# A change to a kernel

A Trainium2 kernel in raw Bass. Each change is traced through the code before it is run; then its result is given, and at the end why.

## The inputs

The reference program's inputs, by name, type and shape:

~~~text
x: float32 [64, 64, 1024]
cond_512: float32 [64, 128]
L0_cond_weights: float32 [4, 64, 64, 3]
L0_cond_biases: float32 [4, 64]
L0_cond_mod_w: float32 [4, 64, 128]
L0_cond_mod_b: float32 [4, 64]
L1_cond_weights: float32 [4, 64, 64, 3]
L1_cond_biases: float32 [4, 64]
L1_cond_mod_w: float32 [4, 64, 128]
L1_cond_mod_b: float32 [4, 64]
L2_cond_weights: float32 [4, 64, 64, 3]
L2_cond_biases: float32 [4, 64]
L2_cond_mod_w: float32 [4, 64, 128]
L2_cond_mod_b: float32 [4, 64]
L3_cond_weights: float32 [4, 64, 64, 3]
L3_cond_biases: float32 [4, 64]
L3_cond_mod_w: float32 [4, 64, 128]
L3_cond_mod_b: float32 [4, 64]
~~~

## The kernel

This version passes the check below.

~~~python
from contextlib import ExitStack
import numpy as np
import concourse.bass as bass
from concourse import mybir
F32 = mybir.dt.float32
F32R = mybir.dt.float32r
ALU = mybir.AluOpType
ACT = mybir.ActivationFunctionType
IDENT = ACT.Identity
NB, C, L, SD = 64, 64, 1024, 128
NBLK, NLAY, K = 4, 4, 3
NL = NBLK * NLAY
SCALE = 1.0 / float(np.sqrt(C * K ** 2))
EPS = 1e-8
M = L // 2
XW = M + 1
ZPAD = 2
GS = 8
NG = NB // GS
NR = 3
QS = 4
STEPS = [(2 * (p // (2 * NBLK)) + p % 2, (p // 2) % NBLK) for p in range(NG * NBLK)]
NS = len(STEPS)
NN = NS * GS
NQ = NN // QS
V_LEAD, G_LEAD = 6, 4
EDGE_SLOTS = (3, 4, 6, 7)
SETUP_SLOTS = {0: (0,), 1: (1,), 2: (2,), 3: ("newton",), 4: ("tables",), 5: (3,), 6: ("R0",), 7: ("R1",), 8: (4,),
               9: ("R2",), 10: ("R3",)}
NJ = 7
ALLBLUR = [1, 6, 15, 20, 15, 6, 1]
ZP, OP, VG, EP = 0, 2, 4, 6
def blur_table():
    t = np.zeros((2 * C, NJ * K), np.float32)
    for half in range(2):
        for j in range(NJ):
            for c in range(K):
                i = 2 * j - 8 - half + 4 + c
                if -6 <= 2 * j - 8 - half <= 2 and 0 <= i < 7:
                    t[half * C:(half + 1) * C, j * K + c] = ALLBLUR[i] / 32.0
    return t
def build(nc, x, style, weights, biases, mod_w, mod_b, ident_d, coef_d, out):
    ctx = ExitStack()
    with ctx:
        def sb(name, shape, dt=F32):
            return ctx.enter_context(nc.sbuf_tensor(name, shape, dt))
        def sem(name):
            return ctx.enter_context(nc.semaphore(name))
        ps = ctx.enter_context(nc.psum_tensor("ps", [128, 8, 512], F32))
        wT = sb("wT", [128, NL, K, C])
        w1nat = sb("w1nat", [C, NBLK, C * K])
        w0f = sb("w0f", [128, NBLK, 4, C])
        w3f = sb("w3f", [128, NBLK, 2, C])
        w2l = sb("w2l", [128, NBLK, 4, C])
        rh = sb("rh", [128, NBLK, NJ, C], F32R)
        rl = sb("rl", [128, NBLK, NJ, C], F32R)
        names = ["S0", "T1", "bz", "E1", "E2", "D3", "ub", "sbb", "c3"]
        tab = {n: sb(f"t_{n}", [128, NBLK, NB]) for n in names}
        Bk = sb("Bk", [128, NBLK + 1, NB])
        nBk = sb("nBk", [128, NBLK + 1, NB])
        X = sb("X", [128, NR * GS, XW])
        raw = [sb(f"raw{i}", [128, 2 * XW]) for i in range(2)]
        ot = [sb(f"ot{i}", [128, L]) for i in range(2)]
        xh = [sb(f"xh{i}", [128, XW + 1], F32R) for i in range(2)]
        xl = [sb(f"xl{i}", [128, XW + 1], F32R) for i in range(2)]
        zh = [sb(f"zh{i}", [128, M + 4], F32R) for i in range(2)]
        zl = [sb(f"zl{i}", [128, M + 4], F32R) for i in range(2)]
        w0q = sb("w0q", [128, QS, 4 * C])
        w0h = [sb(f"w0h{i}", [128, QS, 4 * C], F32R) for i in range(2)]
        w0l = [sb(f"w0l{i}", [128, QS, 4 * C], F32R) for i in range(2)]
        w3q = sb("w3q", [128, 2, QS, C])
        vf = sb("vf", [128, 3, QS, C])
        vh = sb("vh", [128, 3, QS, C], F32R)
        vl = sb("vl", [128, 3, QS, C], F32R)
        gp = sb("gp", [128, QS, 8, C])
        gh = [sb(f"gh{i}", [128, QS, 8, C], F32R) for i in range(2)]
        gl = [sb(f"gl{i}", [128, QS, 8, C], F32R) for i in range(2)]
        xe = sb("xe", [C, GS, 2, 7])
        ze = sb("ze", [C, GS, 2, 7])
        ue = sb("ue", [C, GS, 2, 13])
        b1 = sb("b1", [C, GS, 2, 9])
        b2 = sb("b2", [C, GS, 2, 8])
        ye = sb("ye", [C, GS, 2, 8])
        se = sb("se", [C, GS, 2, 8])
        ve = sb("ve", [C, GS, 2, 5])
        oe = sb("oe", [128, GS, 2, 2])
        en = sb("en", [128, 2, GS, 2])
        def xcols(lo, n):
            return X[:, 2 * GS:3 * GS, :].rearrange("p s m -> p (s m)")[:, lo:lo + n]
        LC = NLAY * C
        wnat = xcols(0, NL * C * K)[0:C].rearrange("p (l w) -> p l w", l=NL)
        wsq = xcols(0, LC * K)[C:128].rearrange("p (l t c) -> p l t c", l=NLAY, t=K)
        wsum = wsq[:, :, 0, :]
        ssq = xcols(LC * K, LC)[C:128].rearrange("p (l b) -> p l b", l=NLAY)
        sall, dall, var, tmp = (xcols(NL * C * K + i * LC, LC).rearrange("p (l b) -> p l b", l=NLAY) for i in range(4))
        mwn = ot[0][:, :].rearrange("p (l d) -> p l d", l=NL // 2)
        mwT = ot[0][:, :].rearrange("p (l c) -> p l c", l=NL)
        rf = [ot[1][:, i * NJ * C:(i + 1) * NJ * C].rearrange("p (j c) -> p j c", j=NJ) for i in range(2)]
        ident = ot[1][:, 2 * NJ * C:2 * NJ * C + 128]
        style_n = ot[1][0:NB, 0:SD]
        vecn = ot[1][0:2 * NL, SD:SD + C]
        misc = sb("misc", [128, 2 * NB + 2 * NL + NJ * K])
        styleT = misc[:, 0:NB]
        beta = misc[:, NB:2 * NB]
        vec = misc[:, 2 * NB:2 * NB + 2 * NL]
        coef = misc[:, 2 * NB + 2 * NL:2 * NB + 2 * NL + NJ * K]
        bv = xcols(LC * K + LC, 2 * NB)[C:128].rearrange("p (i b) -> p i b", i=2)
        s = {n: sem(f"s_{n}") for n in [
            "c_small",
            "tr0", "vec",
            "tr", "wT", "Sp", "sq", "Dp", "var", "rcp", "sqrt", "bp1", "bv1", "bv2", "bp2", "tabs", "w03",
            "rt", "wl", "dve_set", "z0",
            "xcopy", "xhi", "xlo", "conv0", "zhi", "zlo", "convg", "xnew",
            "w3q", "w0q", "w0h", "w0l", "V", "vf", "vh", "vl", "G", "gp", "gh", "gl",
            "xe", "zE", "zv", "ze", "uE", "uv", "ye", "sE", "sv", "ve", "oE", "ov", "en", "eap",
            "xb", "oed", "chv", "chp", "cha"]}
        s_w = [sem(f"s_w{k}") for k in range(NBLK)]
        s_raw = [sem(f"s_raw{i}") for i in range(2)]
        s_out = [sem(f"s_out{i}") for i in range(2)]
        def where(n):
            st, i = divmod(n, GS)
            g, k = STEPS[st]
            return st, k, g * GS + i, (g % NR) * GS + i
        def nth(b, k):
            g, i = divmod(b, GS)
            return STEPS.index((g, k)) * GS + i
        def loads_at(n):
            st, i = divmod(n, GS)
            if st + 2 < NS and STEPS[st + 2][1] == 0 and STEPS[st + 2][0] >= 2:
                return STEPS[st + 2][0] * GS + i
            return None
        def v_at(n):
            q, i = divmod(n + V_LEAD, QS)
            return q if i == 0 and 0 <= q < NQ else None
        def g_at(n):
            q, i = divmod(n + G_LEAD, QS)
            return q if i == 0 and 0 <= q < NQ else None
        def edge_at(n):
            st, i = divmod(n, GS)
            if -4 <= n < 0:
                return 0, n + 4
            return (st + 1, EDGE_SLOTS.index(i)) if n >= 0 and i in EDGE_SLOTS and st + 1 < NS else (None, None)
        def setup_at(n):
            if n == -5:
                return 0, (3, 4)
            k, i = n // (2 * GS) + 1, n % (2 * GS)
            return (k, SETUP_SLOTS.get(i, ())) if 0 <= n and k < NBLK else (None, ())
        FIRST = -V_LEAD
        block = ctx.enter_context(nc.Block())
        @block.sync
        def _(sp):
            def load(b):
                r = raw[b % 2]
                if b >= 2:
                    sp.wait_ge(s["xcopy"], b - 1)
                else:
                    sp.wait_ge(s["z0"], 1)
                sp.dma_start(r[0:C, 1:L + 1], x[b]).then_inc(s_raw[b % 2], 16)
                sp.dma_start(r[C:128, 0:L], x[b]).then_inc(s_raw[b % 2], 16)
            def store(j):
                n = nth(2 * j + 1, NBLK - 1)
                sp.wait_ge(s["xnew"], n + 1)
                sp.wait_ge(s["oed"], 2 * j + 2)
                sp.dma_start(out[2 * j:2 * j + 2].rearrange("b c t -> (b c) t"), ot[j % 2][:, :]) \
                    .then_inc(s_out[j % 2], 16)
            sp.dma_start(ident, ident_d).then_inc(s["c_small"], 16)
            sp.dma_start(style_n, style).then_inc(s["c_small"], 16)
            for k in range(NBLK):
                sp.dma_start(vecn[4 * k:4 * k + 4, :], mod_b[k]).then_inc(s["c_small"], 16)
                sp.dma_start(vecn[NL + 4 * k:NL + 4 * k + 4, :], biases[k]).then_inc(s["c_small"], 16)
            sp.dma_start(coef, coef_d).then_inc(s["c_small"], 16)
            for b in range(2 * GS):
                load(b)
            for n in range(NN + 1):
                if n < NN and loads_at(n) is not None:
                    load(loads_at(n))
                if n >= 1 and n % 2 == 0 and where(n - 1)[1] == NBLK - 1:
                    store(where(n - 1)[2] // 2)
            for i in range(2):
                sp.wait_ge(s_out[i], 16 * (NB // 4))
        @block.tensor
        def _(pe):
            fl = ps[:, EP:EP + 2, :].rearrange("p k n -> p (k n)")
            def twice(at, n, a, b, first=True, last=True):
                for h in range(2):
                    m = pe.matmul(fl[h * C:(h + 1) * C, at:at + n], a, b, start=first, stop=last, skip_group_check=True)
                return m
            def setup(k, stage):
                if stage == 0:
                    pe.wait_ge(s_w[k], 48)
                    if k >= 1:
                        pe.wait_ge(s["ov"], 2 * k - 1)
                    for j in range(2):
                        pe.transpose(fl[:, j * 128:j * 128 + 128], mwn[:, 2 * k + j, :], ident)
                    for l in range(NLAY):
                        w = wnat[:, 4 * k + l, :].rearrange("p (i t) -> p i t", t=K)
                        for t in range(K):
                            a = 4 * C + (l * K + t) * C
                            m = twice(a, C, w[:, :, t], ident[0:C, 0:C])
                    m.then_inc(s["tr"], 1)
                elif stage == 1:
                    pe.wait_ge(s["wT"], k + 1)
                    for l in range(NLAY):
                        m = twice(l * NB, NB, mwT[:, 4 * k + l, :], styleT)
                    m.then_inc(s["Sp"], 1)
                elif stage == 2:
                    pe.wait_ge(s["sq"], k + 1)
                    for l in range(NLAY):
                        m = twice(512 + l * NB, NB, wsum[:, l, :], ssq[:, l, :])
                    m.then_inc(s["Dp"], 1)
                elif stage == 3:
                    pe.wait_ge(s["bv1"], k + 1)
                    for t in range(K):
                        m = pe.matmul(fl[C:128, 0:NB], wT[C:128, 4 * k + 2, t, :], bv[:, 0, :],
                                      start=(t == 0), stop=(t == K - 1), skip_group_check=True)
                    m.then_inc(s["bp1"], 1)
                else:
                    pe.wait_ge(s["bv2"], k + 1)
                    if k >= 1:
                        pe.wait_ge(s["ov"], 2 * k)
                    for t in range(K):
                        m = twice(512, NB, wT[C:128, 4 * k + 3, t, :], bv[:, 1, :], t == 0, t == K - 1)
                    m.then_inc(s["bp2"], 1)
            pe.wait_ge(s["c_small"], (3 + 2 * NBLK) * 16)
            pe.transpose(ps[:, 0, 0:NB], style_n, ident[0:NB, 0:NB])
            for h in range(2):
                m = pe.matmul(ps[h * C:(h + 1) * C, 0, NB:NB + 2 * NL], vecn, ident[0:2 * NL, 0:2 * NL],
                              start=True, stop=True, skip_group_check=True)
            m.then_inc(s["tr0"], 1)
            for stage in range(3):
                if stage == 1:
                    pe.wait_ge(s["vec"], 1)
                setup(0, stage)
            pe.wait_ge(s["z0"], 3)
            def products(out_ap, ah, al, bh, bl, first, last):
                pe.matmul(out_ap, ah, bh, start=first, stop=False, skip_group_check=True)
                pe.matmul(out_ap, ah, bl, start=False, stop=False, skip_group_check=True)
                return pe.matmul(out_ap, al, bh, start=False, stop=last, skip_group_check=True)
            def conv0(n):
                q, i, b = n // QS, n % QS, n % 2
                pe.wait_ge(s["xlo"], n + 1)
                if i == 0:
                    pe.wait_ge(s["w0l"], q + 1)
                if n >= 2:
                    pe.wait_ge(s["zlo"], n - 1)
                for d in range(2):
                    w = slice(d * 128, d * 128 + 128)
                    m = products(ps[:, ZP + b, :], w0h[q % 2][:, i, w], w0l[q % 2][:, i, w],
                                 xh[b][:, d:d + M], xl[b][:, d:d + M], d == 0, d == 1)
                m.then_inc(s["conv0"], 1)
            def convg(n):
                q, i, b = n // QS, n % QS, n % 2
                pe.wait_ge(s["zlo"], n + 1)
                if i % 2 == 0:
                    pe.wait_ge(s["gl"], 2 * q + 1 + i // 2)
                if n >= 2:
                    pe.wait_ge(s["xnew"], n - 1)
                for j, d in enumerate((1, 0, -1, -2)):
                    c = slice(ZPAD + d, ZPAD + d + M)
                    m = products(ps[:, OP + b, :], gh[q % 2][:, i, 2 * j:2 * j + 2, :], gl[q % 2][:, i, 2 * j:2 * j + 2, :],
                                 zh[b][:, c], zl[b][:, c], j == 0, j == 3)
                m.then_inc(s["convg"], 1)
            def v_products(q):
                k = STEPS[q * QS // GS][1]
                pe.wait_ge(s["w3q"], q + 1)
                pe.wait_ge(s["wl"], k + 1)
                if q >= 1:
                    pe.wait_ge(s["gp"], q)
                a = ps[:, VG, :].rearrange("p (o s c) -> p o s c", o=2, s=QS)
                l0, l2 = w2l[:, k, 0:2, :], w2l[:, k, 2:4, :]
                pe.matmul(a, l0, w3q[:, :, :, :], start=True, stop=False, skip_group_check=True)
                pe.matmul(a[:, 1], l2, w3q[:, 0, :, :], start=False, stop=True, skip_group_check=True)
                pe.matmul(ps[:, VG + 1, 0:QS * C].rearrange("p (s c) -> p s c", s=QS), l2, w3q[:, 1, :, :],
                          start=True, stop=True, skip_group_check=True).then_inc(s["V"], 1)
            def g_products(q):
                k = STEPS[q * QS // GS][1]
                pe.wait_ge(s["vl"], q + 1)
                pe.wait_ge(s["rt"], k + 1)
                seen = set()
                for jw in range(NJ - 1):
                    for sg in range(4):
                        for o in range(3):
                            if 4 * sg - 2 * o - 6 != 2 * jw - 8:
                                continue
                            sr = 3 - sg
                            bank, at = VG + sr // 2, (sr % 2) * QS * C
                            m = products(ps[:, bank, at:at + QS * C],
                                         rh[:, k, jw:jw + 2, :], rl[:, k, jw:jw + 2, :],
                                         vh[:, o, :, :], vl[:, o, :, :],
                                         bank not in seen, False)
                            seen.add(bank)
                m.then_inc(s["G"], 1)
            def edge(st, stage):
                k = STEPS[st][1]
                bank = EP + stage % 2
                started = min(NBLK, (st - 1) // 2 + 2)
                if stage < 3:
                    pe.wait_ge(s[("sq", "tabs" if st % 2 == 0 else "var", "bv2")[stage]], started)
                base = ps[0:C, bank, :]
                if stage == 0:
                    pe.wait_ge(s["xe"], st + 1)
                    o = base[:, 0:GS * 10].rearrange("p (s e t) -> p s e t", s=GS, e=2)
                    for t in range(K):
                        m = pe.matmul(o, wT[0:C, 4 * k, t, :], xe[:, :, :, t:t + 5], start=(t == 0), stop=(t == K - 1),
                                      skip_group_check=True)
                    m.then_inc(s["zE"], 1)
                elif stage == 1:
                    pe.wait_ge(s["ze"], st + 1)
                    even = base[:, 0:GS * 12].rearrange("p (s e t) -> p s e t", s=GS, e=2)
                    odd = base[:, GS * 12:GS * 22].rearrange("p (s e t) -> p s e t", s=GS, e=2)
                    w1 = w1nat[:, k, :].rearrange("p (i t) -> p i t", t=K)
                    pe.matmul(even, w1[:, :, 0], ze[:, :, :, 1:7], start=True, stop=False, skip_group_check=True)
                    pe.matmul(even, w1[:, :, 2], ze[:, :, :, 0:6], start=False, stop=True, skip_group_check=True)
                    pe.matmul(odd, w1[:, :, 1], ze[:, :, :, 1:6], start=False, stop=True,
                              skip_group_check=True).then_inc(s["uE"], 1)
                elif stage == 2:
                    pe.wait_ge(s["ye"], st + 1)
                    o = base[:, 0:GS * 12].rearrange("p (s e t) -> p s e t", s=GS, e=2)
                    for t in range(K):
                        m = pe.matmul(o, wT[0:C, 4 * k + 2, t, :], ye[:, :, :, t:t + 6], start=(t == 0),
                                      stop=(t == K - 1), skip_group_check=True)
                    m.then_inc(s["sE"], 1)
                else:
                    pe.wait_ge(s["ve"], st + 1)
                    for h in range(2):
                        o = ps[h * C:(h + 1) * C, bank, 0:GS * 4].rearrange("p (s e t) -> p s e t", s=GS, e=2)
                        for t in range(K):
                            m = pe.matmul(o, wT[0:C, 4 * k + 3, t, :], ve[:, :, :, t:t + 3:2], start=(t == 0),
                                          stop=(t == K - 1), skip_group_check=True)
                    m.then_inc(s["oE"], 1)
            for n in range(FIRST, NN):
                if 0 <= n + 1 < NN:
                    conv0(n + 1)
                k, stages = setup_at(n)
                for stage in stages:
                    if stage in range(5):
                        setup(k, stage)
                if g_at(n) is not None:
                    g_products(g_at(n))
                st, stage = edge_at(n)
                if st is not None and stage < 3:
                    edge(st, stage)
                if n >= 0:
                    convg(n)
                if st is not None and stage == 3:
                    edge(st, stage)
                if v_at(n) is not None:
                    v_products(v_at(n))
        @block.scalar
        def _(act):
            for k in range(NBLK):
                act.dma_start(mwn[:, 2 * k:2 * k + 2, :],
                              mod_w[k].rearrange("(a l) c d -> (l c) a d", l=2)).then_inc(s_w[k], 16)
                act.dma_start(wnat[:, 4 * k:4 * k + 4, :],
                              weights[k].rearrange("l o i t -> o l (i t)")).then_inc(s_w[k], 16)
                act.dma_start(w1nat[:, k, :], weights[k][1].rearrange("o i t -> o (i t)")).then_inc(s_w[k], 16)
            fl = ps[:, EP:EP + 2, :].rearrange("p k n -> p (k n)")
            def xcopy(b):
                act.wait_ge(s_raw[b % 2], 32 * (b // 2 + 1))
                if b >= NR * GS:
                    act.wait_ge(s["xnew"], nth(b - NR * GS, NBLK - 1) + 1)
                    act.wait_ge(s["eap"], nth(b - NR * GS, NBLK - 1) // GS)
                sl = (b // GS % NR) * GS + b % GS
                act.activation(X[:, sl, :], raw[b % 2][:, 0:2 * XW:2], ACT.Copy).then_inc(s["xcopy"], 1)
            def setup(k, stage):
                if stage == 0:
                    act.wait_ge(s["tr"], k + 1)
                    act.activation(mwT[:, 4 * k:4 * k + 4, :].rearrange("p l c -> p (l c)"), fl[:, 0:4 * C], ACT.Copy)
                    act.activation(wT[:, 4 * k:4 * k + 4, :, :].rearrange("p l t c -> p (l t c)"), fl[:, 4 * C:16 * C],
                                   ACT.Copy).then_inc(s["wT"], 1)
                elif stage == 1:
                    act.wait_ge(s["wT"], k + 1)
                    if k == 0:
                        act.wait_ge(s["z0"], 2)
                    lo, hi = slice(0, C), slice(C, 128)
                    for h, dst, l, t in ((lo, w0f[:, k, 0], 0, 0), (lo, w0f[:, k, 2], 0, 2), (lo, w0f[:, k, 3], 0, 1),
                                         (hi, w0f[:, k, 0], 0, 1), (hi, w0f[:, k, 1], 0, 0), (hi, w0f[:, k, 3], 0, 2),
                                         (lo, w3f[:, k, 0], 3, 0), (lo, w3f[:, k, 1], 3, 2), (hi, w3f[:, k, 0], 3, 1)):
                        ins = act.activation(dst[h], wT[h, 4 * k + l, t, :], ACT.Copy)
                    ins.then_inc(s["w03"], 1)
                elif stage == 2:
                    act.wait_ge(s["rcp"], k + 1)
                    act.activation(dall, tmp, ACT.Sqrt).then_inc(s["sqrt"], 1)
            for b in range(4):
                xcopy(b)
            setup(0, 0)
            setup(0, 1)
            setup(0, 2)
            for b in range(4, GS):
                xcopy(b)
            act.wait_ge(s["z0"], 3)
            def xhi(n):
                st, k, b, sl = where(n)
                if k == 0:
                    act.wait_ge(s["xcopy"], b + 1)
                else:
                    act.wait_ge(s["xnew"], n - 2 * GS + 1)
                    act.wait_ge(s["eap"], st - 1)
                if n >= 2:
                    act.wait_ge(s["conv0"], n - 1)
                act.activation(xh[n % 2][:, 0:XW], X[:, sl, :], IDENT, bias=Bk[:, k, b:b + 1]).then_inc(s["xhi"], 1)
            def zhi(n):
                st, k, b, sl = where(n)
                act.wait_ge(s["conv0"], n + 1)
                if n >= 2:
                    act.wait_ge(s["convg"], n - 1)
                act.activation(zh[n % 2][:, ZPAD:ZPAD + M], ps[:, ZP + n % 2, :], IDENT,
                               bias=tab["bz"][:, k, b:b + 1]).then_inc(s["zhi"], 1)
            def xb(n):
                st, k, b, sl = where(n)
                act.wait_ge(s["xlo"], n + 1)
                act.wait_ge(s["en"], st + 1)
                act.activation(X[:, sl, :], X[:, sl, :], IDENT, bias=Bk[:, NBLK, b:b + 1]).then_inc(s["xb"], 1)
            def w0hi(q):
                st, k, b, sl = where(q * QS)
                act.wait_ge(s["bv1"], k + 1)
                act.wait_ge(s["w03"], k + 1)
                if q >= 1:
                    act.wait_ge(s["w0l"], q)
                for i in range(QS):
                    ins = act.activation(w0q[:, i, :], w0f[:, k, :, :].rearrange("p j c -> p (j c)"), ACT.Copy,
                                         scale=tab["S0"][:, k, b + i:b + i + 1])
                ins.then_inc(s["w0q"], 1)
                act.wait_ge(s["w0q"], q + 1)
                if q >= 2:
                    act.wait_ge(s["conv0"], QS * (q - 1))
                act.activation(w0h[q % 2][:, :, :], w0q[:, :, :], ACT.Copy).then_inc(s["w0h"], 1)
            def vhi(q):
                act.wait_ge(s["vf"], q + 1)
                if q >= 1:
                    act.wait_ge(s["G"], q)
                act.activation(vh[:, :, :, :], vf[:, :, :, :], ACT.Copy).then_inc(s["vh"], 1)
            def ghi(q):
                act.wait_ge(s["gp"], q + 1)
                if q >= 2:
                    act.wait_ge(s["convg"], QS * (q - 1))
                for h in (slice(0, 2), slice(2, 4)):
                    act.activation(gh[q % 2][:, h, :, :], gp[:, h, :, :], ACT.Copy).then_inc(s["gh"], 1)
            xhi(0)
            for n in range(FIRST, NN):
                if g_at(n - 2) is not None:
                    ghi(g_at(n - 2))
                if 0 <= n + 1 < NN:
                    zhi(n + 1)
                if 0 < n + 2 < NN:
                    xhi(n + 2)
                if v_at(n - 1) is not None:
                    vhi(v_at(n - 1))
                k, stages = setup_at(n)
                for stage in stages:
                    if stage in (0, 1, 2):
                        setup(k, stage)
                if n >= 0 and where(n)[1] == NBLK - 1:
                    xb(n)
                if n >= 0 and loads_at(n) is not None:
                    xcopy(loads_at(n))
                if n in (-5, -3, -2, -1):
                    at = GS + 2 * (-5, -3, -2, -1).index(n)
                    xcopy(at)
                    xcopy(at + 1)
                if g_at(n) is not None:
                    w0hi(g_at(n))
        @block.vector
        def _(dve):
            chain = [0]
            def link(ins):
                chain[0] += 1
                ins.then_inc(s["dve_set"], 1)
                dve.wait_ge(s["dve_set"], chain[0])
            def bc(a, n):
                return a.unsqueeze(2).broadcast_to([a.shape[0], a.shape[1], n])
            fl = ps[:, EP:EP + 2, :].rearrange("p k n -> p (k n)")
            def setup(k, stage):
                T = {n: t[:, k, :] for n, t in tab.items()}
                mb, bi = vec[:, 4 * k:4 * k + 4], [vec[:, NL + 4 * k + l:NL + 4 * k + l + 1] for l in range(NLAY)]
                def ch(a):
                    return a.broadcast_to([128, NB])
                if stage == 0:
                    dve.wait_ge(s["wT"], k + 1)
                    w = wT[C:128, 4 * k:4 * k + 4, :, :]
                    link(dve.tensor_tensor(wsq, w, w, ALU.mult))
                    link(dve.tensor_tensor(wsum, wsq[:, :, 0, :], wsq[:, :, 1, :], ALU.add))
                    link(dve.tensor_tensor(wsum, wsum, wsq[:, :, 2, :], ALU.add))
                elif stage == 1:
                    dve.wait_ge(s["Sp"], k + 1)
                    link(dve.tensor_tensor(sall, fl[:, 0:4 * NB].rearrange("p (l b) -> p l b", l=NLAY), bc(mb, NB), ALU.add))
                    dve.tensor_tensor(ssq, sall[C:128], sall[C:128], ALU.mult).then_inc(s["sq"], 1)
                elif stage == 2:
                    dve.wait_ge(s["Dp"], k + 1)
                    dve.tensor_scalar(var, fl[:, 512:512 + 4 * NB].rearrange("p (l b) -> p l b", l=NLAY),
                                      SCALE * SCALE, EPS, ALU.mult, ALU.add).then_inc(s["var"], 1)
                    dve.wait_ge(s["var"], k + 1)
                    dve.reciprocal(tmp, var).then_inc(s["rcp"], 1)
                elif stage == "newton":
                    dve.wait_ge(s["sqrt"], k + 1)
                    link(dve.tensor_tensor(tmp, dall, dall, ALU.mult))
                    link(dve.tensor_tensor(tmp, tmp, var, ALU.mult))
                    link(dve.tensor_scalar(tmp, tmp, -0.5 * SCALE, 1.5 * SCALE, ALU.mult, ALU.add))
                    link(dve.tensor_tensor(dall, dall, tmp, ALU.mult))
                elif stage == "tables":
                    dve.scalar_tensor_tensor(tmp[:, 0, :], var[:, 0, :], 1.0 / (SCALE * SCALE), dall[:, 0, :],
                                             ALU.mult, ALU.mult)
                    dve.tensor_copy(T["S0"], sall[:, 0, :])
                    dve.tensor_tensor(T["T1"], dall[:, 0, :], dall[:, 1, :], ALU.mult)
                    dve.tensor_tensor(T["E1"], sall[:, 2, :], sall[:, 1, :], ALU.mult)
                    dve.tensor_tensor(T["E2"], sall[:, 3, :], dall[:, 2, :], ALU.mult)
                    dve.tensor_copy(T["D3"], dall[:, 3, :])
                    dve.tensor_tensor(T["ub"], sall[:, 2, :], ch(bi[1]), ALU.mult)
                    link(dve.tensor_tensor(T["sbb"], sall[:, 3, :], ch(bi[2]), ALU.mult))
                    link(dve.tensor_tensor(T["bz"], tmp[:, 0, :], ch(bi[0]), ALU.mult))
                    dve.tensor_scalar(bv[:, 0, :], T["ub"][C:128], 2.0, None, ALU.mult).then_inc(s["bv1"], 1)
                elif stage in ("R0", "R1", "R2"):
                    t = int(stage[1])
                    w = wT[:, 4 * k + 1, t, :].unsqueeze(1).broadcast_to([128, NJ, C])
                    link(dve.tensor_tensor(rf[min(t, 1)], w, bc(coef.rearrange("p (j t) -> p j t", t=K)[:, :, t], C),
                                           ALU.mult))
                    if t:
                        link(dve.tensor_tensor(rf[0], rf[0], rf[1], ALU.add))
                elif stage == "R3":
                    link(dve.tensor_copy(rh[:, k, :, :], rf[0]))
                    dve.tensor_tensor(rl[:, k, :, :], rf[0], rh[:, k, :, :].bitcast(F32),
                                      ALU.subtract).then_inc(s["rt"], 1)
                elif stage == 3:
                    dve.wait_ge(s["bp1"], k + 1)
                    link(dve.tensor_tensor(bv[:, 1, :], fl[C:128, 0:NB], T["E2"][C:128], ALU.mult))
                    dve.tensor_tensor(bv[:, 1, :], bv[:, 1, :], T["sbb"][C:128], ALU.add).then_inc(s["bv2"], 1)
                else:
                    dve.wait_ge(s["bp2"], k + 1)
                    link(dve.tensor_tensor(T["c3"], fl[:, 512:512 + NB], T["D3"], ALU.mult))
                    link(dve.tensor_tensor(beta, T["c3"], ch(bi[3]), ALU.add))
                    link(dve.tensor_scalar(T["c3"], T["c3"], -1.0, None, ALU.mult))
                    link(dve.tensor_tensor(Bk[:, k + 1, :], Bk[:, k, :], beta, ALU.add))
                    dve.tensor_scalar(nBk[:, k + 1, :], Bk[:, k + 1, :], -1.0, None, ALU.mult).then_inc(s["tabs"], 1)
            link(dve.memset(Bk[:, 0, :], 0.0))
            dve.memset(gp[:, :, :, :], 0.0)
            dve.wait_ge(s["tr0"], 1)
            link(dve.tensor_copy(styleT, ps[:, 0, 0:NB]))
            dve.tensor_copy(vec, ps[:, 0, NB:NB + 2 * NL]).then_inc(s["vec"], 1)
            dve.wait_ge(s["vec"], 1)
            for stage in (0, 1, 2, "newton", "tables", "R0", "R1", "R2", "R3"):
                setup(0, stage)
            dve.wait_ge(s["z0"], 3)
            def xlo(n):
                st, k, b, sl = where(n)
                dve.wait_ge(s["xhi"], n + 1)
                dve.scalar_tensor_tensor(xl[n % 2][:, 0:XW], X[:, sl, :], Bk[:, k, b:b + 1],
                                         xh[n % 2][:, 0:XW].bitcast(F32), ALU.add, ALU.subtract).then_inc(s["xlo"], 1)
            def zlo(n):
                st, k, b, sl = where(n)
                dve.wait_ge(s["zhi"], n + 1)
                dve.scalar_tensor_tensor(zl[n % 2][:, ZPAD:ZPAD + M], ps[:, ZP + n % 2, :], tab["bz"][:, k, b:b + 1],
                                         zh[n % 2][:, ZPAD:ZPAD + M].bitcast(F32), ALU.add, ALU.subtract) \
                    .then_inc(s["zlo"], 1)
            def xnew(n):
                st, k, b, sl = where(n)
                dve.wait_ge(s["convg"], n + 1)
                dve.wait_ge(s["en"], st + 1)
                o = ps[:, OP + n % 2, :]
                if k < NBLK - 1:
                    dve.scalar_tensor_tensor(X[:, sl, 1:M], o[:, 1:M], tab["D3"][:, k, b:b + 1], X[:, sl, 1:M],
                                             ALU.mult, ALU.add).then_inc(s["xnew"], 1)
                    return
                dve.wait_ge(s["xb"], b + 1)
                j = b // 2
                if j >= 2:
                    dve.wait_ge(s_out[j % 2], 16 * (j // 2))
                t = ot[j % 2][(b % 2) * C:(b % 2 + 1) * C, :]
                dve.scalar_tensor_tensor(t[:, 3:L - 1:2], o[0:C, 2:M], tab["D3"][0:C, k, b:b + 1], X[0:C, sl, 2:M],
                                         ALU.mult, ALU.add)
                dve.scalar_tensor_tensor(t[:, 2:L - 2:2], o[C:128, 1:M - 1], tab["D3"][C:128, k, b:b + 1],
                                         X[C:128, sl, 1:M - 1], ALU.mult, ALU.add).then_inc(s["xnew"], 1)
            def vfull(q):
                st, k, b, sl = where(q * QS)
                dve.wait_ge(s["V"], q + 1)
                if q >= 1:
                    dve.wait_ge(s["vl"], q)
                e = tab["E1"][:, k, b:b + QS].unsqueeze(1).unsqueeze(3).broadcast_to([128, 3, QS, C])
                pv = ps[:, VG:VG + 2, :].rearrange("p k (o s c) -> p (k o) s c", s=QS, c=C)[:, 0:3]
                dve.tensor_tensor(vf[:, :, :, :], pv, e, ALU.mult).then_inc(s["vf"], 1)
            def vlo(q):
                dve.wait_ge(s["vh"], q + 1)
                dve.tensor_tensor(vl[:, :, :, :], vf[:, :, :, :], vh[:, :, :, :].bitcast(F32),
                                  ALU.subtract).then_inc(s["vl"], 1)
            def gplace(q, part):
                st, k, b, sl = where(q * QS)
                if part == 0:
                    dve.wait_ge(s["G"], q + 1)
                    if q >= 1:
                        dve.wait_ge(s["gl"], 2 * q)
                pg = ps[:, VG:VG + 2, :].rearrange("p k (o s c) -> p s (k o) c", s=QS, c=C)
                for row in ((0, 1), (0, 1))[part]:
                    if part == 0:
                        src, dst = pg[0:C], gp[row * C:row * C + C, :, row:8:2, :]
                        t1, ns = tab["T1"][0:C, k, b:b + QS], 4
                    else:
                        src, dst = pg[C:128, :, 1:4], gp[row * C:row * C + C, :, 1 + row:6 + row:2, :]
                        t1, ns = tab["T1"][C:128, k, b:b + QS], 3
                    t1 = t1.unsqueeze(2).unsqueeze(3).broadcast_to([C, QS, ns, C])
                    ins = dve.tensor_tensor(dst, src, t1, ALU.mult)
                if part == 1:
                    ins.then_inc(s["gp"], 1)
            def edge(st, stage):
                g, k = STEPS[st]
                b = g * GS
                base = ps[0:C, EP + stage % 2, :]
                def t(name, n):
                    return tab[name][0:C, k, b:b + GS].unsqueeze(2).unsqueeze(3).broadcast_to([C, GS, 2, n])
                if stage == 0:
                    dve.wait_ge(s["zE"], st + 1)
                    dve.tensor_tensor(ze[:, :, :, 1:6], base[:, 0:GS * 10].rearrange("p (s e t) -> p s e t", s=GS, e=2),
                                      t("bz", 5), ALU.add).then_inc(s["zv"], 1)
                elif stage == 1:
                    dve.wait_ge(s["uE"], st + 1)
                    dve.tensor_tensor(ue[:, :, :, 1:12:2], base[:, 0:GS * 12].rearrange("p (s e t) -> p s e t", s=GS, e=2),
                                      t("E1", 6), ALU.mult)
                    dve.tensor_tensor(ue[:, :, :, 2:12:2], base[:, GS * 12:GS * 22].rearrange("p (s e t) -> p s e t", s=GS, e=2),
                                      t("E1", 5), ALU.mult).then_inc(s["uv"], 1)
                elif stage == 2:
                    dve.wait_ge(s["sE"], st + 1)
                    sv_ = base[:, 0:GS * 12].rearrange("p (s e t) -> p s e t", s=GS, e=2)
                    for e in range(2):
                        ins = dve.scalar_tensor_tensor(se[:, :, e, 2 - 2 * e:8 - 2 * e], sv_[:, :, e, :], 0.25,
                                                       tab["E2"][0:C, k, b:b + GS].unsqueeze(2).broadcast_to([C, GS, 6]),
                                                       ALU.mult, ALU.mult)
                    ins.then_inc(s["sv"], 1)
                else:
                    dve.wait_ge(s["oE"], st + 1)
                    o = ps[:, EP + 1, 0:GS * 4].rearrange("p (s t) -> p s t", s=GS)
                    dve.scalar_tensor_tensor(oe[:, :, :, :].rearrange("p s e t -> p s (e t)"), o, 0.125,
                                             tab["D3"][:, k, b:b + GS].unsqueeze(2).broadcast_to([128, GS, 4]),
                                             ALU.mult, ALU.mult) \
                        .then_inc(s["ov"], 1)
            xlo(0)
            for n in range(FIRST, NN):
                if n >= 1:
                    xnew(n - 1)
                if 0 < n + 2 < NN:
                    xlo(n + 2)
                if 0 <= n + 1 < NN:
                    zlo(n + 1)
                if v_at(n - 1) is not None:
                    vlo(v_at(n - 1))
                k, stages = setup_at(n)
                for stage in stages:
                    setup(k, stage)
                st, stage = edge_at(n)
                if st is not None:
                    edge(st, stage)
                if v_at(n) is not None:
                    vfull(v_at(n))
                for part in range(2):
                    if g_at(n - part) is not None:
                        gplace(g_at(n - part), part)
            xnew(NN - 1)
        @block.gpsimd
        def _(pool):
            counts, open_ = {}, {}
            def sig(ins, name="chp", by=1):
                ins.then_inc(s[name], by)
                counts[name] = open_[name] = counts.get(name, 0) + by
            def fence():
                for name, n in open_.items():
                    pool.wait_ge(s[name], n)
                open_.clear()
            def link(ins):
                sig(ins)
                fence()
            for r in raw:
                sig(pool.memset(r[0:C, 0:1], 0.0))
                sig(pool.memset(r[0:C, L + 1:L + 2], 0.0))
                fence()
                link(pool.memset(r[C:128, L:L + 2], 0.0))
            for a in (xe, ze, ue, ye, se):
                link(pool.memset(a[:, :, :, :], 0.0))
            sig(pool.memset(w0f[:, :, :, :], 0.0), "z0")
            sig(pool.memset(w3f[:, :, :, :], 0.0), "z0")
            link(pool.memset(w2l[:, :, :, :], 0.0))
            for a in (zh[0], zh[1], zl[0], zl[1]):
                link(pool.memset(a[:, :].bitcast(F32), 0.0))
            sig(pool.memset(en[:, :, :, :], 0.0), "z0")
            def setup(k):
                pool.wait_ge(s["wT"], k + 1)
                fence()
                lo, hi = slice(0, C), slice(C, 128)
                w = wnat[:, 4 * k + 2, :].rearrange("p (i t) -> p t i", t=K)
                moves = [(lo, w2l[lo, k, 0], w[:, 0]), (lo, w2l[lo, k, 1], w[:, 1]), (lo, w2l[lo, k, 2], w[:, 2]),
                         (hi, w2l[hi, k, 1], w[:, 0]), (hi, w2l[hi, k, 2], w[:, 1]), (hi, w2l[hi, k, 3], w[:, 2])]
                for half in (lo, hi):
                    for h, dst, src in moves:
                        if h == half:
                            sig(pool.tensor_copy(dst, src))
                    fence()
                sig(pool.memset(b1[:, 0, 0, 0:1], 0.0), "wl")
                fence()
            setup(0)
            def w3s(q):
                st, k, b, sl = where(q * QS)
                pool.wait_ge(s["bv1"], k + 1)
                pool.wait_ge(s["w03"], k + 1)
                if q >= 1:
                    pool.wait_ge(s["V"], q)
                e = tab["E2"][:, k, b:b + QS].unsqueeze(1).unsqueeze(3).broadcast_to([128, 2, QS, C])
                w = w3f[:, k, :, :].unsqueeze(2).broadcast_to([128, 2, QS, C])
                sig(pool.tensor_tensor(w3q[:, :, :, :], w, e, ALU.mult), "w3q")
            def w0lo(q):
                pool.wait_ge(s["w0h"], q + 1)
                sig(pool.tensor_tensor(w0l[q % 2][:, :, :], w0q[:, :, :], w0h[q % 2][:, :, :].bitcast(F32),
                                   ALU.subtract), "w0l")
            def glo(q):
                for j, h in enumerate((slice(0, 2), slice(2, 4))):
                    pool.wait_ge(s["gh"], 2 * q + 1 + j)
                    sig(pool.tensor_tensor(gl[q % 2][:, h, :, :], gp[:, h, :, :], gh[q % 2][:, h, :, :].bitcast(F32),
                                           ALU.subtract), "gl")
            def x_ends(st):
                g, k = STEPS[st]
                return X[:, (g % NR) * GS:(g % NR + 1) * GS, :]
            def edge_x(st):
                g, k = STEPS[st]
                b = g * GS
                if k == 0:
                    pool.wait_ge(s["xcopy"], b + GS)
                else:
                    pool.wait_ge(s["xnew"], GS * (st - 1))
                    pool.wait_ge(s["eap"], st - 1)
                if st >= 1:
                    pool.wait_ge(s["zE"], st)
                xv = x_ends(st)
                for e in range(2):
                    lo, hi = (slice(1, 4), slice(0, 3)) if e == 0 else (slice(M - 2, M + 1), slice(M - 3, M))
                    at = 1 - e
                    sig(pool.tensor_tensor(xe[:, :, e, at + 1:at + 6:2], xv[0:C, :, lo],
                                       Bk[0:C, k, b:b + GS].unsqueeze(2).broadcast_to([C, GS, 3]), ALU.add))
                    fence()
                    link(pool.tensor_tensor(xe[:, :, e, at:at + 5:2], xv[C:128, :, hi],
                                            Bk[C:128, k, b:b + GS].unsqueeze(2).broadcast_to([C, GS, 3]), ALU.add))
                xf = xe[:, :, :, :].rearrange("p s e t -> p s (e t)")
                sig(pool.tensor_tensor(xf, xf, tab["S0"][0:C, k, b:b + GS].unsqueeze(2).broadcast_to([C, GS, 14]),
                                   ALU.mult), "xe")
            def edge_z(st):
                g, k = STEPS[st]
                b = g * GS
                pool.wait_ge(s["zv"], st + 1)
                zf = ze[:, :, :, :].rearrange("p s e t -> p s (e t)")
                sig(pool.tensor_tensor(zf, zf, tab["T1"][0:C, k, b:b + GS].unsqueeze(2).broadcast_to([C, GS, 14]),
                                   ALU.mult), "ze")
            def blur(dst, src, n, off, last, name):
                a1, a2 = b1[:, :, :, 0:n + 2], b2[:, :, :, 0:n + 1]
                for e in range(2):
                    o = off[e]
                    ins = pool.tensor_tensor(a1[:, :, e, :], src[:, :, e, o:o + n + 2], src[:, :, e, o + 1:o + n + 3], ALU.add)
                    sig(ins)
                fence()
                link(pool.tensor_tensor(a2, b1[:, :, :, 0:n + 1], b1[:, :, :, 1:n + 2], ALU.add))
                for e in range(2):
                    o = last[e]
                    ins = pool.tensor_tensor(dst[:, :, e, o:o + n], b2[:, :, e, 0:n], b2[:, :, e, 1:n + 1], ALU.add)
                    sig(ins, name if e else "chp")
            def edge_u(st):
                g, k = STEPS[st]
                b = g * GS
                pool.wait_ge(s["uv"], st + 1)
                uv = ue[:, :, :, 1:12]
                link(pool.tensor_tensor(uv, uv, tab["ub"][0:C, k, b:b + GS].unsqueeze(2).unsqueeze(3)
                                        .broadcast_to([C, GS, 2, 11]), ALU.add))
                blur(ye, ue, 7, (0, 3), (1, 0), "ye")
            def edge_s(st):
                g, k = STEPS[st]
                b = g * GS
                pool.wait_ge(s["sv"], st + 1)
                for e in range(2):
                    sv_ = se[:, :, e, 2 - 2 * e:8 - 2 * e]
                    ins = pool.tensor_tensor(sv_, sv_, tab["sbb"][0:C, k, b:b + GS].unsqueeze(2).broadcast_to([C, GS, 6]), ALU.add)
                    sig(ins)
                fence()
                blur(ve, se, 5, (0, 0), (0, 0), "ve")
            def edge_o(st):
                g, k = STEPS[st]
                b = g * GS
                xv = x_ends(st)
                pool.wait_ge(s["ov"], st + 1)
                of = oe[:, :, :, :].rearrange("p s e t -> p s (e t)")
                link(pool.tensor_tensor(of, of, tab["c3"][:, k, b:b + GS].unsqueeze(2).broadcast_to([128, GS, 4]), ALU.add))
                ev = en[:, st % 2, :, :]
                sig(pool.tensor_tensor(ev[0:C], oe[0:C, :, :, 1], xv[0:C, :, 1:M + 1:M - 1], ALU.add))
                fence()
                ins = pool.tensor_tensor(ev[C:128], oe[C:128, :, :, 0], xv[C:128, :, 0:M:M - 1], ALU.add)
                if k == NBLK - 1:
                    link(ins)
                    ins = pool.tensor_tensor(ev, ev, Bk[:, NBLK, b:b + GS].unsqueeze(2).broadcast_to([128, GS, 2]), ALU.add)
                sig(ins, "en")
                fence()
            def edge_apply(st):
                g, k = STEPS[st]
                b = g * GS
                pool.wait_ge(s["xnew"], GS * (st + 1))
                xv, ev = x_ends(st), en[:, st % 2, :, :]
                fence()
                if k < NBLK - 1:
                    link(pool.tensor_copy(xv[C:128, :, 0:M:M - 1], ev[C:128]))
                    link(pool.tensor_copy(xv[C:128, :, M], nBk[C:128, k + 1, b:b + GS]))
                    sig(pool.tensor_copy(xv[0:C, :, 1:M + 1:M - 1], ev[0:C]))
                    sig(pool.tensor_copy(xv[0:C, :, 0], nBk[0:C, k + 1, b:b + GS]), "eap")
                else:
                    sig(pool.memset(b1[:, 0, 0, 0:1], 0.0), "eap")
                fence()
            def finish(n):
                st, k, b, sl = where(n)
                pool.wait_ge(s["en"], st + 1)
                j = b // 2
                if j >= 2:
                    pool.wait_ge(s_out[j % 2], 16 * (j // 2))
                t = ot[j % 2][(b % 2) * C:(b % 2 + 1) * C, :]
                ev = en[:, st % 2, b % GS, :]
                fence()
                link(pool.tensor_copy(t[:, 0:L - 1:L - 2], ev[C:128]))
                sig(pool.tensor_copy(t[:, 1:L:L - 2], ev[0:C]), "oed")
                fence()
            w3s(0)
            for n in range(FIRST, NN):
                st, i = divmod(n, GS)
                if n >= 0:
                    if STEPS[st][1] == NBLK - 1:
                        finish(n)
                    if 1 in setup_at(n)[1]:
                        setup(setup_at(n)[0])
                if n < 0:
                    for at, stage in ((-6, edge_x), (-4, edge_z), (-3, edge_u), (-2, edge_s), (-1, edge_o)):
                        if n == at:
                            stage(0)
                if n >= 1 and n % GS == 1 and st >= 1:
                    edge_apply(st - 1)
                if g_at(n) is not None:
                    w0lo(g_at(n))
                if n >= 0 and st + 1 < NS:
                    for at, stage in ((2, edge_x), (3, edge_z), (4, edge_u), (6, edge_s), (7, edge_o)):
                        if i == at:
                            stage(st + 1)
                if g_at(n - 2) is not None:
                    glo(g_at(n - 2))
                if v_at(n + 2) is not None and v_at(n + 2) > 0:
                    w3s(v_at(n + 2))
def kernel(**inputs):
    import concourse.bacc as bacc
    from concourse.bass_utils import run_bass_kernel_spmd
    nc = bacc.Bacc("TRN2", target_bir_lowering=False, num_devices=1)
    arrays = {}
    def dram(name, a):
        a = np.ascontiguousarray(a)
        arrays[name] = a
        return nc.dram_tensor(name, a.shape, mybir.dt.from_np(a.dtype), kind="ExternalInput").ap()
    x = dram("x_in", inputs["x"])
    style = dram("style_in", inputs["cond_512"])
    weights, biases, mod_w, mod_b = (
        [dram(f"{what}{k}_in", inputs[f"L{k}_cond_{what}"]) for k in range(NBLK)]
        for what in ("weights", "biases", "mod_w", "mod_b"))
    ident_d = dram("ident_in", np.eye(128, dtype=np.float32))
    coef_d = dram("coef_in", blur_table())
    out = nc.dram_tensor("out_x", (NB, C, L), F32, kind="ExternalOutput").ap()
    build(nc, x, style, weights, biases, mod_w, mod_b, ident_d, coef_d, out)
    r = run_bass_kernel_spmd(nc, [arrays], core_ids=[0])
    return r.results[0]["out_x"]
~~~

## The check

Each version is built for the chip and then run in the instruction-level simulator with its race detector on. The run must end, and the outputs must be finite and agree with the reference within bounds. A version can fail by a data race, a semaphore race, a deadlock, NaN or inf, wrong values, a read of memory that it has not written, or a refusal by the build. The simulator fills memory that was never written with NaN and refuses most reads of bytes that still belong to an earlier tile. The race detector takes semaphore waits and drains, with what follows from them, as order. Queue order serves between TensorE's matmuls and transposes, except in the row-tile case below; on another engine it does not order a compute instruction's write after an earlier compute instruction's read, whatever the distance. It also counts as data races, when nothing orders them, two engines on one PSUM bank and 32-partition quadrant, reads included; two matmuls from different row tiles of one tiling mode into one bank and quadrant; and two Pool instructions in which different Q7 cores both read or both write the same 16 partitions, the cores being counted from each operand's start partition. A wait on an engine's compute instruction covers its earlier compute instructions. Most reads of SBUF or PSUM bytes last written under another tensor's name are refused, padding included.

## Change 1, to the kernel above

~~~diff
--- before.py
+++ after.py
@@ -141,12 +141,17 @@
                 return 0, n + 4
             return (st + 1, EDGE_SLOTS.index(i)) if n >= 0 and i in EDGE_SLOTS and st + 1 < NS else (None, None)
         def setup_at(n):
-            if n == -5:
-                return 0, (3, 4)
+            if n < -4:
+                return 0, (9 + n,)
             k, i = n // (2 * GS) + 1, n % (2 * GS)
             return (k, SETUP_SLOTS.get(i, ())) if 0 <= n and k < NBLK else (None, ())
         FIRST = -V_LEAD
         block = ctx.enter_context(nc.Block())
+        def load_weights(engine, k):
+            engine.dma_start(mwn[:, 2 * k:2 * k + 2, :],
+                             mod_w[k].rearrange("(a l) c d -> (l c) a d", l=2)).then_inc(s_w[k], 16)
+            engine.dma_start(wnat[:, 4 * k:4 * k + 4, :], weights[k].rearrange("l o i t -> o l (i t)")).then_inc(s_w[k], 16)
+            engine.dma_start(w1nat[:, k, :], weights[k][1].rearrange("o i t -> o (i t)")).then_inc(s_w[k], 16)
         @block.sync
         def _(sp):
             def load(b):
@@ -171,6 +176,8 @@
             sp.dma_start(coef, coef_d).then_inc(s["c_small"], 16)
             for b in range(2 * GS):
                 load(b)
+                if 1 <= b < NBLK:
+                    load_weights(sp, b)
             for n in range(NN + 1):
                 if n < NN and loads_at(n) is not None:
                     load(loads_at(n))
@@ -335,11 +342,11 @@
                 for stage in stages:
                     if stage in range(5):
                         setup(k, stage)
-                if g_at(n) is not None:
-                    g_products(g_at(n))
                 st, stage = edge_at(n)
                 if st is not None and stage < 3:
                     edge(st, stage)
+                if g_at(n) is not None:
+                    g_products(g_at(n))
                 if n >= 0:
                     convg(n)
                 if st is not None and stage == 3:
@@ -348,12 +355,7 @@
                     v_products(v_at(n))
         @block.scalar
         def _(act):
-            for k in range(NBLK):
-                act.dma_start(mwn[:, 2 * k:2 * k + 2, :],
-                              mod_w[k].rearrange("(a l) c d -> (l c) a d", l=2)).then_inc(s_w[k], 16)
-                act.dma_start(wnat[:, 4 * k:4 * k + 4, :],
-                              weights[k].rearrange("l o i t -> o l (i t)")).then_inc(s_w[k], 16)
-                act.dma_start(w1nat[:, k, :], weights[k][1].rearrange("o i t -> o (i t)")).then_inc(s_w[k], 16)
+            load_weights(act, 0)
             fl = ps[:, EP:EP + 2, :].rearrange("p k n -> p (k n)")
             def xcopy(b):
                 act.wait_ge(s_raw[b % 2], 32 * (b // 2 + 1))
@@ -381,12 +383,9 @@
                 elif stage == 2:
                     act.wait_ge(s["rcp"], k + 1)
                     act.activation(dall, tmp, ACT.Sqrt).then_inc(s["sqrt"], 1)
-            for b in range(4):
-                xcopy(b)
-            setup(0, 0)
-            setup(0, 1)
-            setup(0, 2)
-            for b in range(4, GS):
+            for stage in range(3):
+                setup(0, stage)
+            for b in range(GS):
                 xcopy(b)
             act.wait_ge(s["z0"], 3)
             def xhi(n):
@@ -438,12 +437,12 @@
                     act.activation(gh[q % 2][:, h, :, :], gp[:, h, :, :], ACT.Copy).then_inc(s["gh"], 1)
             xhi(0)
             for n in range(FIRST, NN):
-                if g_at(n - 2) is not None:
-                    ghi(g_at(n - 2))
                 if 0 <= n + 1 < NN:
                     zhi(n + 1)
                 if 0 < n + 2 < NN:
                     xhi(n + 2)
+                if g_at(n - 2) is not None:
+                    ghi(g_at(n - 2))
                 if v_at(n - 1) is not None:
                     vhi(v_at(n - 1))
                 k, stages = setup_at(n)
@@ -599,6 +598,11 @@
                     ins = dve.tensor_tensor(dst, src, t1, ALU.mult)
                 if part == 1:
                     ins.then_inc(s["gp"], 1)
+            def glo0():
+                for j, h in enumerate((slice(0, 2), slice(2, 4))):
+                    dve.wait_ge(s["gh"], 1 + j)
+                    dve.tensor_tensor(gl[0][:, h, :, :], gp[:, h, :, :], gh[0][:, h, :, :].bitcast(F32),
+                                      ALU.subtract).then_inc(s["gl"], 1)
             def edge(st, stage):
                 g, k = STEPS[st]
                 b = g * GS
@@ -646,6 +650,8 @@
                 st, stage = edge_at(n)
                 if st is not None:
                     edge(st, stage)
+                if n == -2:
+                    glo0()
                 if v_at(n) is not None:
                     vfull(v_at(n))
                 for part in range(2):
@@ -707,6 +713,8 @@
                 sig(pool.tensor_tensor(w0l[q % 2][:, :, :], w0q[:, :, :], w0h[q % 2][:, :, :].bitcast(F32),
                                    ALU.subtract), "w0l")
             def glo(q):
+                if q == 0:
+                    return
                 for j, h in enumerate((slice(0, 2), slice(2, 4))):
                     pool.wait_ge(s["gh"], 2 * q + 1 + j)
                     sig(pool.tensor_tensor(gl[q % 2][:, h, :, :], gp[:, h, :, :], gh[q % 2][:, h, :, :].bitcast(F32),
~~~

### Trace

1. Hunks in order.
- `setup_at`: block 0 stage 3 moves to n = -6, stage 4 stays at n = -5 (banks 6, 7; `bp1`, `bv2`, `bp2`, `tabs`).
- `load_weights`: new helper writing `mwn`, `wnat`, `w1nat`, with `s_w[k]`.
- Sync: weights of k = 1..3 are issued after `load(1..3)`.
- TensorE: `edge` stages 0..2 come before `g_products`.
- ScalarE: only k = 0 weights stay; `setup(0, 0..2)` precedes all eight `xcopy`.
- ScalarE loop: `ghi` moves behind `zhi` and `xhi`.
- VectorE: `glo0` at n = -2 writes `gl[0]` and increments `gl` twice.
- Pool: `glo(0)` returns at once; its `gh` waits and its two `sig(..., "gl")` calls go.

2. `setup_at`. `FIRST` is -6, so `n < -4` gives stage 3 at -6 and stage 4 at -5. Stage 3 writes `fl[C:128, 0:NB]` after `bv1` ≥ 1, which covers VectorE's stage 1 read of bank 6. Stage 4 writes bank 7 after `bv2` ≥ 1, incremented by VectorE at -6, which covers the `var` read. ScalarE filters on `(0, 1, 2)` and Pool on `n >= 0`, so neither sees the new entry.

3. Weight loads. Can `load(2)`, waiting `xcopy` ≥ 1, block something that `xcopy(0)` needs? `xcopy(0)` now follows ScalarE's `setup(0, 0..2)`, which needs `s_w[0]` (ScalarE's own DMAs), `c_small` (issued before any load), `z0` and `rcp`. None lies behind `load(2)`. `s_w[k]` is still awaited at 48, all three DMAs. `wnat` for block k takes columns 768k.. on partitions 0..63 of X slots 16..23; `wsq` lies on 64..127, `sall` from column 3072, and `xcopy(0..15)` writes slots 0..15. The ranges are disjoint.

4. TensorE swap. `g_at(n)` and an edge stage coincide at n = -4 (stage 0) and at i = 4 (stage 1). At -4, `edge(0, 0)` waits `xe` ≥ 1 from `edge_x(0)`, which needs `xcopy` ≥ 8 and no `G`. At n = 4, `edge(1, 1)` waits `var` ≥ 2 (n = 2) and `ze` ≥ 2 (Pool, n = 3). At n = 12 it waits `tabs` ≥ 2 (n = 8). The edge loses the inherited `vl` and `rt` waits. Its bank 7 write follows VectorE's stage 3 read of the step before through `ze` ← `zv`, a later VectorE instruction. The setup matmuls from rows 64..127 into bank 7 are closed by `var` and `tabs`.

5. `ghi` move. `ghi(q)` runs at n = 4q-2. For q = 0 no `zhi` or `xhi` runs at n = -2. For q = 1, `zhi(3)` waits `conv0` ≥ 4 and `convg` ≥ 2; `xhi(4)` waits `xcopy` ≥ 5 and `conv0` ≥ 3. `convg(1)` needs `gl` ≥ 1 only, so no cycle passes through `gh` ≥ 3. The overwrites of `zh` and `xh` rest on their own `convg` and `conv0` waits, which cover `zlo(1)` and `xlo(2)`.

6. `glo0`. It reads `gp` and `gh[0]` after `gh` ≥ 1, 2; `ghi(0)` waited `gp` ≥ 1, so both are written. Both SBUF inputs start at partition 0, and an F32R output on VectorE has the form of `vlo`. Its neighbours, `edge(0, 2)` and `vfull(1)`, touch `se`, `vf` and banks 6, 4, 5. `gplace(1, 0)` overwrites `gp` after `gl` ≥ 2. Can two engines race to fill `gl`? Pool's first increment follows `gh` ≥ 3 ← `gp` ≥ 2 ← VectorE's wait `gl` ≥ 2. Values 1 and 2 belong to VectorE and 3 onward to Pool, so the waits in `convg` and `gplace` stay unambiguous.

7. Pool's private count. `sig` does `counts[name] = open_[name] = counts.get(name, 0) + by`, and `fence` waits `pool.wait_ge(s[name], n)` on that number. Before the change the count after `glo(q)` was 2q+2, equal to the semaphore. Now it is 2q, while the two instructions of `glo(q)` raise `gl` to 2q+1 and 2q+2. The fence's `gl` wait is met by increments already ordered before `glo(q)`, so it is unambiguous but covers neither instruction of `glo(q)`.

8. Does a later wait cover `glo(q)` in time? The check counts two unordered Pool instructions in which different cores both read or both write the same 16 partitions, cores counted from the operand's start. `glo` runs on 128 partitions, so cores 4..7 read and write 64..127. An operand starting at partition 64 puts cores 0..3 there. The Trainium skill, "GPSIMD Engine Reference", states that consecutive Pool instructions are no barrier between Q7 cores.
- `glo(1)` at n = 2: `edge_z(1)` at n = 3 uses partitions 0..63; at n = 4 `w0lo(2)` starts at partition 0, and the `link` in `edge_u` waits `chp` on a later instruction. Covered.
- `glo(2)` at n = 6: `edge_o(1)` at n = 7 opens with a 128-partition `link` before `ev[C:128]`. Covered.
- The same pattern holds for steps 0..5, since `edge_apply` and `setup` come at i = 1.

9. Step 6 is `(0, 3)`, n = 48..55, where `finish(n)` opens each Pool trip. At n = 50: `finish(50)`, then `edge_x(7)` ending in `sig(..., "xe")`, then `glo(13)`, which raises `gl` to 27 and 28 with the count at 26. At n = 51, b = 3 and j = 1, so there is no `s_out` wait, and `en` ≥ 7 was met at n = 47. `fence()` waits on `xe`, an instruction before `glo(13)`, and on `gl` ≥ 26. Next comes `link(pool.tensor_copy(t[:, 0:L - 1:L - 2], ev[C:128]))`. It reads partitions 64..127 with cores 0..3, and since b is odd it writes `ot[1][64:128]` with cores 0..3. `glo(13)` reads `gp`, `gh[1]` and writes `gl[1]` on those partitions with cores 4..7. No wait lies between them; the former wait `gl` ≥ 28 was the closing line. The bytes differ, but the rule as stated goes by partitions.

10. Later trips. The case recurs at n = 55 (`glo(14)`, count 28, semaphore 30; `finish(55)` precedes the `link` of `edge_o`) and in every k = 3 step. The last `glo(63)` at n = 250 precedes `finish(251)` in the same way.

11. Weighing. Steps 2 to 6 close on waits; no cycle, no unwritten read and no illegal operand appears, and the values are unchanged. The stale count in Pool's `fence` removes the only order between `glo(13)` and `finish(51)`, on every schedule. A semaphore complaint about the lowered wait ranks below, because its value is reached by ordered increments. The remaining doubt is whether the detector also needs shared bytes. The forecast is a data race between Pool cores, first met at n = 51.

Verdict before the run: it fails with a data race (chance of passing: 17 in 100).

### Result

The version failed with a data race.

~~~text
RaceCondition: Serialization hazard (Pool instruction with Q7 core 4 reading SBUF partitions 64-79 then Pool instruction with Q7 core 0 reading SBUF partitions 64-79): the earlier instruction is Pool instruction #297 and engine Pool is only synchronized with Pool instructions through #295 when the current instruction issues; two Q7 cores both reading, or both writing, the same 16 SBUF partitions at the same time can corrupt data and hang the Pool engine (seen on trn2 hardware). Make the Pool engine wait for the earlier instruction's completion before it issues the current one.
Earlier instruction:
I-16567 :  PL TensorTensor wait:S[s_gh]>=28 out=[dt.float32r@gl1_set+1024:[[2048, 128], [1, 1024]]] in=[dt.float32@gp_set+1024:[[2048, 128], [1, 1024]], dt.float32@gh1_set+1024:[[2048, 128], [1, 1024]]] op=AluOpType.subtract  update:S[s_gl]++1
Current instruction:
I-16571 :  PL TensorCopy wait:S[s_gl]>=26 out=[dt.float32@ot1_set+65536:[[1024, 64], [1022, 2]]] in=[dt.float32@en_set+2054:[[32, 64], [1, 2]]]  update:S[s_chp]++1
~~~

## Trying a fix

Steps 7 and 9 found this: `s_gl` ≥ 26 is the stale count, and I-16567 (#297) of `glo(13)` stays uncovered at I-16571. Pool's `counts` must start at VectorE's two `gl` increments, restoring every later fence.

~~~diff
--- before.py
+++ after.py
@@ -661,5 +661,5 @@
         @block.gpsimd
         def _(pool):
-            counts, open_ = {}, {}
+            counts, open_ = {"gl": 2}, {}
             def sig(ins, name="chp", by=1):
                 ins.then_inc(s[name], by)
~~~

The first Pool `sig` on `gl` now records 3, and `glo(q)` ends at 2q+2, equal to the semaphore. The fence in `finish(51)` waits for 28 and covers both instructions of `glo(13)`. Only counts made by ordered increments are awaited, and `open_` stays empty, so no early wait or deadlock is added. The remaining risk is a fault in trips after n = 51, which the first run did not reach; the moved lines there look closed. Chance of passing: 90 in 100.

The patched version passed the check.

The run confirms that the corrected count orders the reported pair in the simulator; the patched version was not run on a chip. The patch cures the fault: Pool again awaits the two halves of `glo(q)`. It keeps the whole change and gives back only the overlap that the stale wait allowed. "must start" is too strong: a line `counts["gl"] = 2` before the `return` of `glo(0)` would serve as well. No run tested a hunk alone.

## Why change 1 failed

The deciding rule comes from the check and the message: two cores must not both read, or both write, the same 16 partitions unordered, even in different tensors. Before the change, Pool made every `gl` increment itself, so its private count matched the semaphore and the fence protected these lines. The message reports corruption and hangs on trn2. This kernel was not run on a chip.

The trace in hindsight. Step 7 found the cause and step 9 followed it to the reported pair; both hold. The result settles the doubt of step 11: shared bytes are not needed. The patched version keeps every hunk and passes, which agrees with steps 2 to 6 in the simulator. The recurrences of step 10 were not run with the stale count, since the failing run stopped at the first pair.

To carry over. When increments of a semaphore move to another engine, recompute every wait built from a privately kept count of it, such as Pool's `fence()`. Then check that, before each Pool instruction, some wait or drain still covers every earlier one with which it would make different cores both read, or both write, the same 16 partitions, the cores being counted from each operand's start partition; here a 128-partition instruction stood before one whose operand starts at partition 64.
